# A change to a kernel

A Trainium2 kernel in raw Bass. Each change is traced through the code before it is run; then its result is given, and at the end why.

## The inputs

The reference program's inputs, by name, type and shape:

~~~text
x: float32 [16, 512, 128]
adj: float32 [512, 512]
L0_gnn_Wg0: float32 [128, 128]
L0_gnn_bg0: float32 [128]
L0_gnn_Wg1: float32 [128, 128]
L0_gnn_bg1: float32 [128]
L0_gnn_Wih: float32 [4, 512, 128]
L0_gnn_Whh: float32 [4, 512, 128]
L0_gnn_bih: float32 [4, 512]
L0_gnn_bhh: float32 [4, 512]
L1_gnn_W1: float32 [128, 128]
L1_gnn_b1: float32 [128]
L1_gnn_W2: float32 [128, 128]
L1_gnn_b2: float32 [128]
~~~

## The kernel

This version passes the check below. Parts that the changes do not touch are left out, as marked.

~~~python
from contextlib import ExitStack
import concourse.bass as bass
from concourse import mybir
ALU = mybir.AluOpType
ACT = mybir.ActivationFunctionType
F32 = mybir.dt.float32
U32 = mybir.dt.uint32
I32 = mybir.dt.int32
AX = mybir.AxisListType
P = 128
N = 512
NT = N // P
LS = 16
B = 16
D = 128
GROUPS = B // NT
LB = N // LS
SWEEPS = 36
STEPS = N - 2
DEFLATION_ROUNDS = 3
ROOT_STEPS = 10
LEVELS = [32, 64, 128, 256, 512]
NB = 16
def lstm_shape(p):
    nb = (1, 2, 2, 4)[p - 1]
    return nb, N // p, nb * (N // p), B // nb // 2
def folded(n):
    return P <= n < N
# ... lines 29 to 45 left out
PRODS, ASKS = job_counts()
def program(nc, x, adj, wg0, bg0, wg1, bg1, wih, whh, bih, bhh, w1, b1, w2, b2, out):
    with ExitStack() as ctx:
        def sb(name, shape, dt=F32):
            return ctx.enter_context(nc.sbuf_tensor(name, shape, dt))
        def sem(name):
            return ctx.enter_context(nc.semaphore(name))
        bank = [ctx.enter_context(nc.psum_tensor(f"bank{i}", [P, N], F32)) for i in range(8)]
        lapw = sb("lapw", [P, NT, N + P]); lap = lapw[:, :, 0:N]; pan = lapw[:, :, N:].rearrange("p t (q j s) -> p t q j s", q=4, s=2)
        ident = sb("ident", [P, P]); pick = sb("pick", [P, 32])
        ones = sb("ones", [P, N])
# ... lines 57 to 61 left out
        swap = sb("swap", [P, NT, NB, 2]); panx = sb("panx", [2 * NB, 2, N])
        pair = sb("pair", [P, N, 2]); vyrow = sb("vyrow", [P, N]); scrow = sb("scrow", [P, N]); gated = sb("gated", [P, 2]); inv = sb("inv", [P, 2])
        yz = sb("yz", [P, NT, 32 + 2 * NB]); tz = sb("tz", [P, NT, 1 + 2 * NB]); xn = sb("xn", [P, 4]); sq = sb("sq", [P, 2, NT])
        a1 = sb("a1", [P, NT]); ycol = sb("ycol", [P, NT]); pcol = sb("pcol", [P, NT])
        bm = sb("bm", [P, NT]); ats = sb("ats", [P, NT]); w0 = sb("w0", [P, NT]); jcol = sb("jcol", [P, 3, NT]); xp = sb("xp", [P, 2]); ts = sb("ts", [P, 8])
        tail = sb("tail", [P, N])
        vrow = sb("vrow", [P, N])
        shift = sb("shift", [P, 2])
        junk = sb("junk", [P, N])
        vcols = sb("vcols", [P, NT, N])
        diag_row = sb("diag_row", [P, N])
        off_row = sb("off_row", [P, N])
        tau_row = sb("tau_row", [P, N])
        sc = sb("sc", [P, 32])
        c4 = sb("c4", [P, 32])
# ... lines 77 to 86 left out
        vt, vt2, mix, pole_gap = hid[:, 0:4, :], hid[:, 4:8, :], hid[:, 8:12, :], hid[:, 12:16, :]
        acols, gate_row = mix, vrow
# ... lines 89 to 92 left out
        ltm = sb("ltm", [P, NT, N]); onehot = sb("onehot", [P, NT, N])
# ... lines 94 to 105 left out
        dval = nc.dram_tensor("dval", (N,), F32, kind="Internal").ap()
# ... lines 107 to 119 left out
        dve_link = sem("dve_link")
        pre_ops = sem("pre_ops"); pre_prods = sem("pre_prods"); sqrt_in = sem("sqrt_in"); sqrt_out = sem("sqrt_out")
        a_ready = sem("a_ready"); norm_in = sem("norm_in"); tail_link = sem("tail_link"); tail_in = sem("tail_in"); tail_ps = sem("tail_ps"); v2_ready = sem("v2_ready"); edge_ready = sem("edge_ready"); p_ready = sem("p_ready"); w0_ready = sem("w0_ready"); norm_ps = sem("norm_ps"); norm_root = sem("norm_root"); rowz_ps = sem("rowz_ps")
        y_done = sem("y_done"); x_ready = sem("x_ready"); vy_ps = sem("vy_ps"); vy_saved = sem("vy_saved"); x2_ready = sem("x2_ready"); vp_ps = sem("vp_ps")
        w_ready = sem("w_ready"); w2_ready = sem("w2_ready"); panx_ps = sem("panx_ps"); panx_sb = sem("panx_sb"); update_ps = sem("update_ps"); updated = sem("updated")
# ... lines 125 to 159 left out
        def _(pool):
# ... lines 161 to 168 left out
            def link(ins):
                n[0] += 1
                ins.then_inc(pool_link, 1)
                pool.wait_ge(pool_link, n[0])
# ... lines 173 to 182 left out
            for k in range(STEPS):
                t0 = (k + 1) // P
                pool.wait_ge(a_ready, k + 1)
                if k:
                    pool.wait_ge(tail_ps, k)
                pool.tensor_tensor(sq[:, 0, t0:], acols[:, t0:, k], ltm[:, t0:, k + 1], ALU.mult).then_inc(tail_link, 1)
                linked += 1
                pool.wait_ge(tail_link, linked)
                if t0 == NT - 1:
                    pool.tensor_tensor(xn[:, 2:3], sq[:, 0, t0:], sq[:, 0, t0:], ALU.mult).then_inc(tail_in, 1)
                else:
                    pool.tensor_tensor(sq[:, 1, t0:], sq[:, 0, t0:], sq[:, 0, t0:], ALU.mult).then_inc(tail_link, 1)
                    linked += 1
                    for t in range(t0 + 1, NT - 1):
                        pool.wait_ge(tail_link, linked)
                        pool.tensor_tensor(sq[:, 1, t:t + 1], sq[:, 1, t:t + 1], sq[:, 1, t - 1:t], ALU.add).then_inc(tail_link, 1)
                        linked += 1
                    pool.wait_ge(tail_link, linked)
                    pool.tensor_tensor(xn[:, 2:3], sq[:, 1, NT - 1:], sq[:, 1, NT - 2:NT - 1], ALU.add).then_inc(tail_in, 1)
# ... lines 202 to 217 left out
        def _(act):
# ... lines 219 to 267 left out
            for k in range(STEPS):
                t0, j = (k + 1) // P, k % NB
                T = NT - t0
                act.wait_ge(norm_ps, k + 1)
                act.activation(ts[:, 0:1], bank[0][:, 0:1], ACT.Sqrt).then_inc(norm_root, 1)
                if k:
                    act.wait_ge(w_ready, k)
                    act.activation(swap[:, t0:, (k - 1) % NB, 1], pan[:, t0:, 0, (k - 1) % NB, 0], ACT.Copy).then_inc(w2_ready, 1)
                if j == 0 and k:
                    act.wait_ge(panx_ps, k // NB)
                    act.activation(panx[:, 0, t0 * P:], bank[1][0:2 * NB, t0 * P:], ACT.Copy)
                    act.activation(panx[:, 1, t0 * P:], bank[2][0:2 * NB, t0 * P:], ACT.Copy).then_inc(panx_sb, 1)
                    act.wait_ge(updated, k // NB)
                act.activation(tz[:, t0:, 0], lap[:, t0:, k + 1], ACT.Copy).then_inc(edge_ready, 1)
                act.wait_ge(x_ready, k + 1)
                act.activation(swap[:, t0:, j, 0], vcols[:, t0:, k], ACT.Copy)
                act.activation(pan[:, t0:, :, j, 1], vcols[:, t0:, k].unsqueeze(2).to_broadcast([P, T, 4]), ACT.Copy).then_inc(v2_ready, 1)
                act.wait_ge(p_ready, k + 1)
                act.activation(w0[:, t0:], pcol[:, t0:], ACT.Copy, scale=tau_row[:, k:k + 1]).then_inc(w0_ready, 1)
                act.wait_ge(a_ready, k + 2)
                act.activation(vyrow[:, k:k + 1], bank[3][:, 0:1], ACT.Copy).then_inc(vy_saved, 1)
            act.wait_ge(w_ready, STEPS)
            act.activation(swap[:, NT - 1:, (STEPS - 1) % NB, 1], pan[:, NT - 1:, 0, (STEPS - 1) % NB, 0], ACT.Copy).then_inc(w2_ready, 1)
            act.activation(tz[:, NT - 1:, 0], lap[:, NT - 1:, N - 1], ACT.Copy).then_inc(edge_ready, 1)
            for w in range(SWEEPS):
                act.wait_ge(root_in, 3 * w + 1)
# ... lines 294 to 298 left out
            def copy_vt(lv, n, job, dst):
                act.wait_ge(dc_prods, PRODS[lv, job])
                W = max(n, P)
                for t in range(NT):
                    g = t * P // W * W
                    m = act.activation(dst[:, t, g:g + W], bank[4 + t][:, 0:W], ACT.Copy)
                m.then_inc(vt_copied, 1)
            for lv, n in enumerate(LEVELS):
                F = N if n == N else n if folded(n) else NT * n
# ... lines 308 to 318 left out
                W = max(n, P)
# ... lines 320 to 337 left out
        def _(pe):
# ... lines 339 to 419 left out
            def unit(k):
                return ident[:, (k + 1) % P:(k + 1) % P + 1].to_broadcast([P, P])
            for k in range(STEPS):
                t0, j = (k + 1) // P, k % NB
                T, c0 = NT - t0, t0 * P
                pe.wait_ge(norm_in, 2 * (k + 1))
                pe.matmul(bank[0][:, 0:2], ones[:, 0:P], xn[:, 0:2], start=True, stop=True).then_inc(norm_ps, 1)
                if k:
                    pe.wait_ge(w_ready, k)
                    pe.wait_ge(v2_ready, k)
                if j == 0 and k:
                    pe.wait_ge(w2_ready, k)
                    for t in range(t0, NT):
                        pe.transpose(bank[1][0:2 * NB, t * P:(t + 1) * P], lapw[:, t, N:N + 2 * NB], ident[:])
# ... lines 434 to 436 left out
                    for t in range(t0, NT):
                        pe.matmul(bank[4 + t][:, c0:], panx[:, 0, t * P:(t + 1) * P], panx[:, 1, c0:], start=True, stop=True).then_inc(update_ps, 1)
                    pe.wait_ge(updated, k // NB)
                for t in range(t0, NT):
                    strips = lapw[:, t, c0:].rearrange("p (u q i) -> p u q i", q=4, i=32)
# ... lines 442 to 447 left out
                if k:
                    pe.wait_ge(vy_saved, k)
                pe.wait_ge(tail_in, k + 1)
                pe.matmul(bank[4][:, 0:1], ones[:, 0:P], xn[:, 2:3], start=True, stop=True).then_inc(tail_ps, 1)
                pe.wait_ge(x_ready, k + 1)
                pe.matmul(bank[3][:, 0:1], ones[:, 0:P], xp[:, 0:1], start=True, stop=True).then_inc(vy_ps, 1)
                pe.wait_ge(x2_ready, k + 1)
                pe.matmul(bank[2][:, 4 * NB:4 * NB + 1], ones[:, 0:P], xp[:, 1:2], start=True, stop=True).then_inc(vp_ps, 1)
            j = STEPS % NB
            pe.wait_ge(w_ready, STEPS)
            pe.wait_ge(v2_ready, STEPS)
            pe.matmul(bank[2][:, 0:2 * j], unit(STEPS), lapw[:, NT - 1, N:N + 2 * j], start=True, stop=True).then_inc(rowz_ps, 1)
            pe.wait_ge(diag_in, 1)
            for t in range(NT):
                pe.matmul(bank[0][:, t * P:(t + 1) * P], ones[:, 0:P], diag[:, t, :], start=True, stop=True)
# ... lines 463 to 472 left out
                def spread(seeds, into, job):
                    pe.wait_ge(dc_ops, ASKS[lv, job])
                    w = min(n, P)
                    for t in range(NT):
                        m = pe.matmul(into[:, t * w:(t + 1) * w], mask, seeds[:, t, 0:w], start=True, stop=True)
                    m.then_inc(dc_prods, 1)
                def fold(seeds, into, job):
                    if not folded(n):
                        return spread(seeds, into, job)
                    pe.wait_ge(dc_ops, ASKS[lv, job])
                    win = win128 if n == P else win256
                    top = P - every
                    for u in range(wt):
                        for g in range(groups):
                            m = pe.matmul(into[:, u * P:(u + 1) * P], win[:, top - g * every:top - g * every + P], seeds[:, g * wt + u, 0:P],
                                          start=(g == 0), stop=(g == groups - 1))
                    m.then_inc(dc_prods, 1)
                def move(job):
                    pe.wait_ge(dc_ops, ASKS[lv, job])
                    for mt in range(NT):
                        g = mt // wt * wt
                        for kt in range(g, g + wt):
                            m = pe.matmul(bank[1][:, 4 * mt:4 * mt + 4], ga[:, kt, (mt - g) * P:(mt - g + 1) * P], cols[:, 0:4, kt],
                                          start=(kt == g), stop=(kt == g + wt - 1))
                    m.then_inc(dc_prods, 1)
                def turn(by, src, at):
                    if at:
                        pe.wait_ge(vt_copied, at)
                    for mt in range(NT):
                        g = mt // wt * wt
                        for kt in range(g, g + wt):
                            m = pe.matmul(bank[4 + mt][:, 0:W], by[:, kt, (mt - g) * P:(mt - g + 1) * P], src[:, kt, g * P:g * P + W],
                                          start=(kt == g), stop=(kt == g + wt - 1))
                    m.then_inc(dc_prods, 1)
# ... lines 507 to 559 left out
            def go():
                n[0] += 1
                pe.wait_ge(bt_ops, n[0])
# ... lines 563 to 628 left out
        def _(dve):
            V = nc.vector
            cnt = [0]
            def link(ins):
                cnt[0] += 1
                ins.then_inc(dve_link, 1)
                dve.wait_ge(dve_link, cnt[0])
# ... lines 636 to 650 left out
            for p in range(1, 5):
                nb, nw, cols_, its = lstm_shape(p)
                L = 2 * (p - 1)
                with dve.Fori(0, its) as i:
                    n = [0]
                    def lk(ins):
                        n[0] += 1
                        ins.then_inc(dve_link, 1)
                        dve.wait_ge(dve_link, i * L + (base + n[0]))
# ... lines 660 to 681 left out
            def normalise(G, first, ready, used):
                base = cnt[0]
                with dve.Fori(0, GROUPS) as i:
                    n = [0]
                    def lk(ins):
                        n[0] += 1
                        ins.then_inc(dve_link, 1)
                        dve.wait_ge(dve_link, i * LNL + (base + n[0]))
                    LNL = first(i, lk, n)
# ... lines 691 to 723 left out
            def add_hidden(i, lk, n):
                for j in range(NT):
                    dve.wait_ge(back_ps, 4 * i + (j + 1))
                    r = xs[:, bass.ds(4 * i + j, 1), :, :].rearrange("p b t d -> p (b t d)")
                    V.tensor_tensor(gb[:, j, :], r, bank[j][:], ALU.add).then_inc(back_used, 1)
                dve.wait_ge(back_used, 4 * i + 4)
                return 4 * NT + 2
# ... lines 731 to 791 left out
            V.memset(pair[:], 0.0)
            link(V.memset(scrow[:], 0.0))
            steps = [0]
            def put(ins):
                steps[0] += 1
                ins.then_inc(tri_link, 1)
                return steps[0]
            def after(at):
                dve.wait_ge(tri_link, at)
            bcol_ = pole_gap
            V.tensor_copy(bcol_[:, :, 0], lap[:, :, 0])
            V.tensor_tensor(acols[:, :, 0], lap[:, :, 0], ltm[:, :, 0], ALU.mult).then_inc(a_ready, 1)
            def norms(k):
                t0, e = (k + 1) // P, (k + 1) % P
                a = acols[:, t0:, k]
                dve.wait_ge(a_ready, k + 1)
                V.tensor_tensor(xn[:, 1:2], acols[:, t0, k:k + 1], ident[:, e:e + 1], ALU.mult).then_inc(norm_in, 1)
                V.tensor_tensor_reduce(jcol[:, 0, t0:], a, a, 1.0, 1e-32, ALU.mult, ALU.add, xn[:, 0:1]).then_inc(norm_in, 1)
            norms(0)
            adds = 0
            rowz = 0
            def panel_rows(row, j, T):
                return row[:, 0:2 * j].unsqueeze(1).to_broadcast([P, T, 2 * j])
            def panel_cols(j, t0):
                return swap[:, t0:, 0:j, :].rearrange("p t j s -> p t (j s)")
            for k in range(STEPS):
                t0, j = (k + 1) // P, k % NB
                T, c0 = NT - t0, t0 * P
                v, a_ = vcols[:, t0:, k], acols[:, t0:, k]
# ... lines 821 to 826 left out
                dve.wait_ge(norm_root, k + 1)
                put(V.reciprocal(ts[:, 3:4], ts[:, 0:1]))
                a = put(V.tensor_scalar(ts[:, 1:2], bank[0][:, 1:2], 0.0, 0.5, ALU.is_ge, ALU.subtract))
                after(a)
                a = put(V.tensor_scalar(ts[:, 4:5], ts[:, 3:4], bank[0][:, 0:1], ts[:, 0:1], ALU.mult, ALU.add))
                after(a)
                a = put(V.tensor_tensor(pair[:, k, 0:1], ts[:, 4:5], ts[:, 1:2], ALU.mult))
                b = put(V.scalar_tensor_tensor(pair[:, k, 1:2], ts[:, 4:5], ts[:, 1:2], bank[0][:, 1:2], ALU.mult, ALU.add))
                after(a)
                vdone = put(V.scalar_tensor_tensor(v, onehot[:, t0:, k + 1], pair[:, k, 0:1], a_, ALU.mult, ALU.add))
                after(b)
                put(V.reciprocal(inv[:], pair[:, k, :]))
                dve.wait_ge(y_done, k + 1)
                a = put(V.tensor_tensor(yz[:, t0:, 0:32], bank[1][:, 0:T * 32].rearrange("p (t i) -> p t i", i=32),
                                        pick[:].unsqueeze(1).to_broadcast([P, T, 32]), ALU.mult))
                if j:
                    dve.wait_ge(w2_ready, k)
                    dve.wait_ge(v2_ready, k)
                    a = put(V.tensor_tensor(yz[:, t0:, 32:32 + 2 * j], panel_cols(j, t0), panel_rows(bank[1][:, T * 32:T * 32 + 32], j, T), ALU.mult))
                    rowz += 1
                    dve.wait_ge(rowz_ps, rowz)
                    c = put(V.tensor_tensor(tz[:, t0:, 1:1 + 2 * j], panel_cols(j, t0), panel_rows(bank[2], j, T), ALU.mult))
                after(a)
                y = put(V.tensor_reduce(ycol[:, t0:], yz[:, t0:, 0:32 + 2 * j], AX.X, ALU.add))
                if j:
                    after(c)
                dve.wait_ge(edge_ready, k + 1)
                a1done = put(V.tensor_reduce(a1[:, t0:], tz[:, t0:, 0:1 + 2 * j], AX.X, ALU.add))
                after(max(y, vdone))
                V.tensor_tensor_reduce(jcol[:, 1, t0:], v, ycol[:, t0:], 1.0, 0.0, ALU.mult, ALU.add, xp[:, 0:1]).then_inc(x_ready, 1)
                dve.wait_ge(tail_ps, k + 1)
                g = put(V.tensor_scalar(gate_row[:, k:k + 1], bank[4][:, 0:1], 1e-24, -1.0, ALU.is_gt, ALU.mult))
                after(a1done)
                if k:
                    dve.wait_ge(w0_ready, k)
                p = put(V.scalar_tensor_tensor(pcol[:, t0:], a1[:, t0:], pair[:, k, 0:1], ycol[:, t0:], ALU.mult, ALU.add))
                after(g)
                g = put(V.tensor_scalar(gated[:], inv[:], gate_row[:, k:k + 1], None, ALU.mult))
                after(g)
                V.tensor_tensor(tau_row[:, k:k + 1], gated[:, 0:1], gated[:, 1:2], ALU.mult).then_inc(p_ready, 1)
                b = put(V.scalar_tensor_tensor(bcol_[:, t0:, k + 1], pcol[:, t0:], gated[:, 0:1], a1[:, t0:], ALU.mult, ALU.add))
                dve.wait_ge(p_ready, k + 1)
                c = put(V.tensor_scalar(scrow[:, k:k + 1], tau_row[:, k:k + 1], gated[:, 0:1], -1.0, ALU.mult, ALU.mult))
                after(b)
                b = put(V.tensor_tensor(bm[:, t0:], bcol_[:, t0:, k + 1], ltm[:, t0:, k + 1], ALU.mult))
                after(c)
                c = put(V.scalar_tensor_tensor(ats[:, t0:], a_, scrow[:, k:k + 1], ltm[:, t0:, k + 1], ALU.mult, ALU.mult))
                V.tensor_tensor_reduce(jcol[:, 2, t0:], v, pcol[:, t0:], 0.5, 0.0, ALU.mult, ALU.add, xp[:, 1:2]).then_inc(x2_ready, 1)
                after(c)
                dve.wait_ge(vy_ps, k + 1)
                V.scalar_tensor_tensor(acols[:, t0:, k + 1], ats[:, t0:], bank[3][:, 0:1], bm[:, t0:], ALU.mult, ALU.add).then_inc(a_ready, 1)
                dve.wait_ge(norm_ps, k + 1)
                if k + 1 < STEPS:
                    norms(k + 1)
                dve.wait_ge(vp_ps, k + 1)
                a = put(V.tensor_scalar(ts[:, 6:7], bank[2][:, 4 * NB:4 * NB + 1], tau_row[:, k:k + 1], tau_row[:, k:k + 1], ALU.mult, ALU.mult))
                after(a)
                dve.wait_ge(w0_ready, k + 1)
                V.scalar_tensor_tensor(pan[:, t0:, :, j, 0], v.unsqueeze(2).to_broadcast([P, T, 4]), ts[:, 6:7], w0[:, t0:].unsqueeze(2).to_broadcast([P, T, 4]),
                                       ALU.mult, ALU.subtract).then_inc(w_ready, 1)
            j = STEPS % NB
            dve.wait_ge(rowz_ps, rowz + 1)
            dve.wait_ge(w2_ready, STEPS)
            dve.wait_ge(edge_ready, STEPS + 1)
            after(put(V.tensor_tensor(tz[:, NT - 1:, 1:1 + 2 * j], panel_cols(j, NT - 1), panel_rows(bank[2], j, 1), ALU.mult)))
            after(put(V.tensor_reduce(bcol_[:, NT - 1:, N - 1], tz[:, NT - 1:, 0:1 + 2 * j], AX.X, ALU.add)))
            dve.wait_ge(a_ready, STEPS + 1)
            for t in range(NT):
                V.tensor_tensor_reduce(junk[:, t * P:(t + 1) * P], bcol_[:, t, t * P:(t + 1) * P], ident[:], 1.0, 0.0, ALU.mult, ALU.add, c4[:, t:t + 1])
# ... lines 896 to 898 left out
            for t in range(NT):
                V.tensor_scalar(diag[:, t, :], ident[:], c4[:, t:t + 1], None, ALU.mult)
                m = V.tensor_scalar(wide[:, t, :], ident[:], c4[:, 4 + t:5 + t], None, ALU.mult)
            m.then_inc(diag_in, 1)
            dve.wait_ge(vy_saved, STEPS)
            after(put(V.tensor_tensor(tail[:, 0:STEPS], vyrow[:, 0:STEPS], scrow[:, 0:STEPS], ALU.mult)))
            after(put(V.tensor_tensor(tail[:, 0:STEPS], tail[:, 0:STEPS], pair[:, 0:STEPS, 1], ALU.mult)))
# ... lines 906 to 908 left out
            link(V.tensor_tensor(junk[:, 0:STEPS], pair[:, 0:STEPS, 1], gate_row[:, 0:STEPS], ALU.mult))
            link(V.tensor_tensor(off_row[:, 0:STEPS], off_row[:, 0:STEPS], junk[:, 0:STEPS], ALU.add))
            link(V.tensor_tensor(diag_row[:, 1:STEPS + 1], diag_row[:, 1:STEPS + 1], tail[:, 0:STEPS], ALU.add))
# ... lines 912 to 978 left out
            M = LS - 1
            def mark(ins):
                cnt[0] += 1
                ins.then_inc(dve_link, 1)
                return cnt[0]
            def since(at):
                dve.wait_ge(dve_link, at)
            def L(i, n=1):
                return lq[:, i:i + n]
# ... lines 988 to 1149 left out
            def put(ins):
                cnt[0] += 1
                ins.then_inc(dve_link, 1)
                return cnt[0]
            def after(at):
                dve.wait_ge(dve_link, at)
            def ask(lv, job, ins):
                asked[0] += 1
                assert ASKS[lv, job] == asked[0], (lv, job)
                ins.then_inc(dc_ops, 1)
            def got(lv, job):
                dve.wait_ge(dc_prods, PRODS[lv, job])
            def C(i, t=None):
                return cols[:, i, :] if t is None else cols[:, i, t:t + 1]
            D_, Z_, LIVE, KEY, RHO, TOL = range(6)
            link(V.memset(rows[:], 0.0))
            for lv, n in enumerate(LEVELS):
# ... lines 1167 to 1171 left out
                F = N if n == N else n if folded(n) else NT * n
                FT = NT * n if narrow else N
# ... lines 1174 to 1177 left out
                def mat(tile):
                    if flat:
                        return tile[:, 0, 0:NT * n].rearrange("p (a b j) -> p a b j", b=1, j=n)
                    return tile[:, :, 0:n].rearrange("p (a b) j -> p a b j", b=wt)
                def mat_t(tile, t):
                    return tile[:, 0, t * n:(t + 1) * n] if flat else tile[:, t, 0:n]
                def colb(i):
                    return C(i).rearrange("p (a b) -> p a b", b=wt).unsqueeze(3).to_broadcast([P, groups, wt, n])
                def rowb(row):
                    return row.rearrange("p (a j) -> p a j", j=n).unsqueeze(2).to_broadcast([P, groups, wt, n])
                def row_t(row, t):
                    return row[:, t // wt * n:t // wt * n + n]
                def Q(i, shift=0):
                    return rows[:, i, 1 + shift:1 + shift + F]
                def T(i):
                    return rows[:, i, 1:1 + FT]
                def seed(col, seeds):
                    w = min(n, P)
                    e = em[:, 0, :] if narrow else ident[:]
                    return V.tensor_tensor(seeds[:, :, 0:w], e.unsqueeze(1).to_broadcast([P, NT, w]), C(col).unsqueeze(2).to_broadcast([P, NT, w]), ALU.mult)
                def full(src, dst):
                    k = P // n
                    return V.tensor_tensor(dst[:, :, 0:P].rearrange("p t (k j) -> p t k j", j=n),
                                           src[:, 0, 0:NT * n].rearrange("p (t j) -> p t j", j=n).unsqueeze(2).to_broadcast([P, NT, k, n]),
                                           blk[:, lv, 0:P:n].unsqueeze(1).unsqueeze(3).to_broadcast([P, NT, k, n]), ALU.mult)
# ... lines 1203 to 1219 left out
                def sorted_in(job):
                    got(lv, job)
                    link(V.tensor_copy(cols[:, 0:4, :], bank[1][:, 0:16].rearrange("p (t c) -> p c t", c=4)))
# ... lines 1223 to 1398 left out
                def distances(origin, off, first):
                    if n > P:
                        for t in tiles:
                            m = V.tensor_scalar(mat_t(mix, t), row_t(T(2), t), C(origin, t), C(off, t), ALU.subtract, ALU.subtract)
                        after(put(m))
                        return
                    if first:
                        link(V.tensor_tensor(mat(pole_gap), rowb(T(2)), colb(origin), ALU.subtract))
                    link(V.tensor_tensor(mat(mix), mat(pole_gap), colb(off), ALU.subtract))
                def invert():
                    if n <= P:
                        link(V.reciprocal(mat(mix), mat(mix)))
                        return mix
                    lo, hi = slice(0, n // 2), slice(n // 2, n)
                    link(V.tensor_tensor(dif[:, :, lo], mix[:, :, lo], mix[:, :, hi], ALU.mult))
                    link(V.reciprocal(dif[:, :, lo], dif[:, :, lo]))
                    V.tensor_tensor(pole_gap[:, :, lo], dif[:, :, lo], mix[:, :, hi], ALU.mult)
                    link(V.tensor_tensor(pole_gap[:, :, hi], dif[:, :, lo], mix[:, :, lo], ALU.mult))
                    return pole_gap
# ... lines 1418 to 1558 left out
            def step(ins):
                steps[0] += 1
                ins.then_inc(bt_ops, 1)
            got = [0]
            def result():
                got[0] += 1
                dve.wait_ge(bt_prods, got[0])
# ... lines 1566 to 1621 left out
INPUTS = ['x', 'adj', 'L0_gnn_Wg0', 'L0_gnn_bg0', 'L0_gnn_Wg1', 'L0_gnn_bg1', 'L0_gnn_Wih', 'L0_gnn_Whh', 'L0_gnn_bih', 'L0_gnn_bhh',
          'L1_gnn_W1', 'L1_gnn_b1', 'L1_gnn_W2', 'L1_gnn_b2']
def kernel(**inputs):
# ... lines 1625 to 1629 left out
    for name in INPUTS:
        a = np.ascontiguousarray(inputs[name])
        arrays[f"in_{name}"] = a
        args.append(nc.dram_tensor(f"in_{name}", a.shape, mybir.dt.from_np(a.dtype), kind="ExternalInput").ap())
    args.append(nc.dram_tensor("out_x", (16, 512, 128), F32, kind="ExternalOutput").ap())
# ... lines 1635 to 1638 left out
~~~

## The check

Each version is built for the chip and then run in the instruction-level simulator with its race detector on. The run must end, and the outputs must be finite and agree with the reference within bounds. A version can fail by a data race, a semaphore race, a deadlock, NaN or inf, wrong values, a read of memory that it has not written, or a refusal by the build. The simulator fills memory that was never written with NaN and refuses most reads of bytes that still belong to an earlier tile.

## Change 1, to the kernel above

~~~diff
--- before.py
+++ after.py
@@ -60,10 +60,11 @@
         pidxi = sb("pidxi", [P, 1], I32)
         fence = sb("fence", [P, 1])
         swap = sb("swap", [P, NT, NB, 2]); panx = sb("panx", [2 * NB, 2, N])
-        pair = sb("pair", [P, N, 2]); vyrow = sb("vyrow", [P, N]); scrow = sb("scrow", [P, N]); gated = sb("gated", [P, 2]); inv = sb("inv", [P, 2])
-        yz = sb("yz", [P, NT, 32 + 2 * NB]); tz = sb("tz", [P, NT, 1 + 2 * NB]); xn = sb("xn", [P, 4]); sq = sb("sq", [P, 2, NT])
-        a1 = sb("a1", [P, NT]); ycol = sb("ycol", [P, NT]); pcol = sb("pcol", [P, NT])
-        bm = sb("bm", [P, NT]); ats = sb("ats", [P, NT]); w0 = sb("w0", [P, NT]); jcol = sb("jcol", [P, 3, NT]); xp = sb("xp", [P, 2]); ts = sb("ts", [P, 8])
+        ends_row = sb("ends_row", [P, N, 2]); p_row = sb("p_row", [P, N]); cn_row = sb("cn_row", [P, N])
+        yz = sb("yz", [P, NT, 32 + 2 * NB]); tz = sb("tz", [P, NT, 1 + 2 * NB]);
+        ya = sb("ya", [P, NT, 2]); yam = sb("yam", [P, NT, 2]); pcol = sb("pcol", [P, NT]); nbcol = sb("nbcol", [P, NT]); w0 = sb("w0", [P, NT]); jcol = sb("jcol", [P, 3, NT])
+        al = sb("al", [P, 2]); coef = sb("coef", [P, 5]); root = sb("root", [P, 2]); wts = sb("wts", [P, 5]); th = sb("th", [P, 2]); zy = sb("zy", [P, 2]); xk = sb("xk", [P, 2])
+        xd = sb("xd", [P, 3]); ts = sb("ts", [P, 2])
         tail = sb("tail", [P, N])
         vrow = sb("vrow", [P, N])
         shift = sb("shift", [P, 2])
@@ -85,7 +86,7 @@
         zt = sb("zt", [LB, 4, LS]); pause = sb("pause", [LB, 1]); spare = sb("spare", [LB, 4]); zero = sb("zero", [LB, 1])
         hid = sb("hid", [P, B, N])
         vt, vt2, mix, pole_gap = hid[:, 0:4, :], hid[:, 4:8, :], hid[:, 8:12, :], hid[:, 12:16, :]
-        acols, gate_row = mix, vrow
+        acols = vcols
         xs = sb("xs", [P, B, NT, D]); ga = sb("ga", [P, NT, N]); gb = sb("gb", [P, NT, N])
         wg = sb("wg", [P, 4, D]); bias_rows = sb("bias_rows", [P, 3, N]); bcol = sb("bcol", [P, 2, 4, 4]); b1col = sb("b1col", [P, 1])
         stat = sb("stat", [P, 4, B * NT]); mean = sb("mean", [P, 2 * NT]); sums_ = sb("sums_", [P, 4 * NT]); pausep = sb("pausep", [P, 4])
@@ -119,8 +120,8 @@
         s_in = sem("s_in"); s_const = sem("s_const"); s_pool = sem("s_pool")
         dve_link = sem("dve_link")
         pre_ops = sem("pre_ops"); pre_prods = sem("pre_prods"); sqrt_in = sem("sqrt_in"); sqrt_out = sem("sqrt_out")
-        a_ready = sem("a_ready"); norm_in = sem("norm_in"); tail_link = sem("tail_link"); tail_in = sem("tail_in"); tail_ps = sem("tail_ps"); v2_ready = sem("v2_ready"); edge_ready = sem("edge_ready"); p_ready = sem("p_ready"); w0_ready = sem("w0_ready"); norm_ps = sem("norm_ps"); norm_root = sem("norm_root"); rowz_ps = sem("rowz_ps")
-        y_done = sem("y_done"); x_ready = sem("x_ready"); vy_ps = sem("vy_ps"); vy_saved = sem("vy_saved"); x2_ready = sem("x2_ready"); vp_ps = sem("vp_ps")
+        a_ready = sem("a_ready"); am_ready = sem("am_ready"); al_ready = sem("al_ready"); coef_link = sem("coef_link"); coef_ready = sem("coef_ready"); v2_ready = sem("v2_ready"); edge_ready = sem("edge_ready"); p_ready = sem("p_ready"); w0_ready = sem("w0_ready"); norm_root = sem("norm_root"); rowz_ps = sem("rowz_ps")
+        y_done = sem("y_done"); x_ready = sem("x_ready"); vy_ps = sem("vy_ps"); vy_saved = sem("vy_saved");
         w_ready = sem("w_ready"); w2_ready = sem("w2_ready"); panx_ps = sem("panx_ps"); panx_sb = sem("panx_sb"); update_ps = sem("update_ps"); updated = sem("updated")
         tri_link = sem("tri_link"); diag_in = sem("diag_in"); diag_ps = sem("diag_ps"); s_out = sem("s_out")
         block = ctx.enter_context(nc.Block())
@@ -181,24 +182,28 @@
             pool.memset(spare[:, 0:1], 0.0).then_inc(vt_clear, 1)
             linked = 0
             for k in range(STEPS):
-                t0 = (k + 1) // P
+                t0, j = (k + 1) // P, k % NB
+                T = NT - t0
+                if k == 0:
+                    pool.wait_ge(a_ready, 1)
+                else:
+                    pool.wait_ge(y_done, k)
+                if j == 0 and k:
+                    pool.wait_ge(panx_ps, k // NB)
+                pool.tensor_copy(pan[:, t0:, :, j, 0], onehot[:, t0:, k + 1].unsqueeze(2).to_broadcast([P, T, 4])).then_inc(am_ready, 1)
                 pool.wait_ge(a_ready, k + 1)
-                if k:
-                    pool.wait_ge(tail_ps, k)
-                pool.tensor_tensor(sq[:, 0, t0:], acols[:, t0:, k], ltm[:, t0:, k + 1], ALU.mult).then_inc(tail_link, 1)
-                linked += 1
-                pool.wait_ge(tail_link, linked)
-                if t0 == NT - 1:
-                    pool.tensor_tensor(xn[:, 2:3], sq[:, 0, t0:], sq[:, 0, t0:], ALU.mult).then_inc(tail_in, 1)
-                else:
-                    pool.tensor_tensor(sq[:, 1, t0:], sq[:, 0, t0:], sq[:, 0, t0:], ALU.mult).then_inc(tail_link, 1)
-                    linked += 1
-                    for t in range(t0 + 1, NT - 1):
-                        pool.wait_ge(tail_link, linked)
-                        pool.tensor_tensor(sq[:, 1, t:t + 1], sq[:, 1, t:t + 1], sq[:, 1, t - 1:t], ALU.add).then_inc(tail_link, 1)
-                        linked += 1
-                    pool.wait_ge(tail_link, linked)
-                    pool.tensor_tensor(xn[:, 2:3], sq[:, 1, NT - 1:], sq[:, 1, NT - 2:NT - 1], ALU.add).then_inc(tail_in, 1)
+                pool.tensor_tensor(pan[:, t0:, :, j, 1], acols[:, t0:, k].unsqueeze(2).to_broadcast([P, T, 4]),
+                                   ltm[:, t0:, k + 1].unsqueeze(2).to_broadcast([P, T, 4]), ALU.mult).then_inc(am_ready, 1)
+                pool.wait_ge(al_ready, k + 1)
+                pool.tensor_scalar(coef[:, 0:1], al[:, 0:1], 0.0, 0.5, ALU.is_ge, ALU.subtract).then_inc(coef_ready, 1)
+                pool.tensor_scalar(coef[:, 1:2], al[:, 0:1], al[:, 0:1], al[:, 1:2], ALU.mult, ALU.add).then_inc(coef_link, 1)
+                pool.wait_ge(coef_link, linked + 1)
+                pool.wait_ge(coef_ready, 3 * k + 1)
+                pool.tensor_tensor(coef[:, 2:3], coef[:, 1:2], coef[:, 0:1], ALU.mult).then_inc(coef_ready, 1)
+                pool.tensor_scalar(coef[:, 3:4], al[:, 1:2], 1e-24, 1e37, ALU.is_le, ALU.mult).then_inc(coef_link, 1)
+                linked += 2
+                pool.wait_ge(coef_link, linked)
+                pool.tensor_tensor(coef[:, 4:5], coef[:, 3:4], coef[:, 1:2], ALU.add).then_inc(coef_ready, 1)
             pool.memset(spare[:, 1:2], 0.0).then_inc(rot_used, 1)
             pool.memset(spare[:, 2:3], 0.0).then_inc(rot_used, 1)
             for w in range(SWEEPS):
@@ -267,27 +272,26 @@
             act.activation(disrow[:], degrow[:], ACT.Sqrt).then_inc(sqrt_out, 1)
             for k in range(STEPS):
                 t0, j = (k + 1) // P, k % NB
-                T = NT - t0
-                act.wait_ge(norm_ps, k + 1)
-                act.activation(ts[:, 0:1], bank[0][:, 0:1], ACT.Sqrt).then_inc(norm_root, 1)
-                if k:
-                    act.wait_ge(w_ready, k)
-                    act.activation(swap[:, t0:, (k - 1) % NB, 1], pan[:, t0:, 0, (k - 1) % NB, 0], ACT.Copy).then_inc(w2_ready, 1)
                 if j == 0 and k:
                     act.wait_ge(panx_ps, k // NB)
                     act.activation(panx[:, 0, t0 * P:], bank[1][0:2 * NB, t0 * P:], ACT.Copy)
                     act.activation(panx[:, 1, t0 * P:], bank[2][0:2 * NB, t0 * P:], ACT.Copy).then_inc(panx_sb, 1)
                     act.wait_ge(updated, k // NB)
                 act.activation(tz[:, t0:, 0], lap[:, t0:, k + 1], ACT.Copy).then_inc(edge_ready, 1)
-                act.wait_ge(x_ready, k + 1)
-                act.activation(swap[:, t0:, j, 0], vcols[:, t0:, k], ACT.Copy)
-                act.activation(pan[:, t0:, :, j, 1], vcols[:, t0:, k].unsqueeze(2).to_broadcast([P, T, 4]), ACT.Copy).then_inc(v2_ready, 1)
-                act.wait_ge(p_ready, k + 1)
-                act.activation(w0[:, t0:], pcol[:, t0:], ACT.Copy, scale=tau_row[:, k:k + 1]).then_inc(w0_ready, 1)
-                act.wait_ge(a_ready, k + 2)
-                act.activation(vyrow[:, k:k + 1], bank[3][:, 0:1], ACT.Copy).then_inc(vy_saved, 1)
-            act.wait_ge(w_ready, STEPS)
-            act.activation(swap[:, NT - 1:, (STEPS - 1) % NB, 1], pan[:, NT - 1:, 0, (STEPS - 1) % NB, 0], ACT.Copy).then_inc(w2_ready, 1)
+                act.wait_ge(am_ready, 2 * k + 2)
+                act.activation(swap[:, t0:, j, 0], pan[:, t0:, 0, j, 1], ACT.Copy).then_inc(v2_ready, 1)
+                act.wait_ge(al_ready, k + 1)
+                act.activation(root[:, 0:1], al[:, 0:1], ACT.Sqrt, scale=al[:, 0:1], bias=al[:, 1:2]).then_inc(norm_root, 1)
+                act.wait_ge(norm_root, 2 * k + 1)
+                act.wait_ge(coef_ready, 3 * k + 1)
+                act.activation(root[:, 1:2], coef[:, 0:1], ACT.Copy, scale=root[:, 0:1]).then_inc(norm_root, 1)
+                act.wait_ge(p_ready, 2 * k + 2)
+                act.activation(w0[:, t0:], pcol[:, t0:], ACT.Copy, scale=th[:, 0:1]).then_inc(w0_ready, 1)
+                act.activation(p_row[:, k:k + 1], wts[:, 0:1], ACT.Copy)
+                act.activation(tau_row[:, k:k + 1], th[:, 0:1], ACT.Copy)
+                act.wait_ge(w_ready, k + 1)
+                act.activation(swap[:, t0:, j, 1], pan[:, t0:, 0, j, 0], ACT.Copy).then_inc(w2_ready, 1)
+                act.activation(ends_row[:, k, :], bank[3][:, 0:3:2], ACT.Copy).then_inc(vy_saved, 1)
             act.activation(tz[:, NT - 1:, 0], lap[:, NT - 1:, N - 1], ACT.Copy).then_inc(edge_ready, 1)
             for w in range(SWEEPS):
                 act.wait_ge(root_in, 3 * w + 1)
@@ -422,13 +426,11 @@
             for k in range(STEPS):
                 t0, j = (k + 1) // P, k % NB
                 T, c0 = NT - t0, t0 * P
-                pe.wait_ge(norm_in, 2 * (k + 1))
-                pe.matmul(bank[0][:, 0:2], ones[:, 0:P], xn[:, 0:2], start=True, stop=True).then_inc(norm_ps, 1)
                 if k:
                     pe.wait_ge(w_ready, k)
-                    pe.wait_ge(v2_ready, k)
                 if j == 0 and k:
                     pe.wait_ge(w2_ready, k)
+                    pe.wait_ge(v2_ready, k)
                     for t in range(t0, NT):
                         pe.transpose(bank[1][0:2 * NB, t * P:(t + 1) * P], lapw[:, t, N:N + 2 * NB], ident[:])
                         m = pe.transpose(bank[2][0:2 * NB, t * P:(t + 1) * P], swap[:, t, :, :].rearrange("p j s -> p (j s)"), ident[:])
@@ -437,6 +439,8 @@
                     for t in range(t0, NT):
                         pe.matmul(bank[4 + t][:, c0:], panx[:, 0, t * P:(t + 1) * P], panx[:, 1, c0:], start=True, stop=True).then_inc(update_ps, 1)
                     pe.wait_ge(updated, k // NB)
+                pe.wait_ge(a_ready, k + 1)
+                pe.wait_ge(am_ready, 2 * k + 2)
                 for t in range(t0, NT):
                     strips = lapw[:, t, c0:].rearrange("p (u q i) -> p u q i", q=4, i=32)
                     for q in range(4):
@@ -447,15 +451,10 @@
                     pe.matmul(bank[2][:, 0:2 * j], unit(k), lapw[:, t0, N:N + 2 * j], start=True, stop=True).then_inc(rowz_ps, 1)
                 if k:
                     pe.wait_ge(vy_saved, k)
-                pe.wait_ge(tail_in, k + 1)
-                pe.matmul(bank[4][:, 0:1], ones[:, 0:P], xn[:, 2:3], start=True, stop=True).then_inc(tail_ps, 1)
-                pe.wait_ge(x_ready, k + 1)
-                pe.matmul(bank[3][:, 0:1], ones[:, 0:P], xp[:, 0:1], start=True, stop=True).then_inc(vy_ps, 1)
-                pe.wait_ge(x2_ready, k + 1)
-                pe.matmul(bank[2][:, 4 * NB:4 * NB + 1], ones[:, 0:P], xp[:, 1:2], start=True, stop=True).then_inc(vp_ps, 1)
+                pe.wait_ge(x_ready, 2 * k + 2)
+                pe.matmul(bank[3][:, 0:3], ones[:, 0:P], xd[:], start=True, stop=True).then_inc(vy_ps, 1)
             j = STEPS % NB
             pe.wait_ge(w_ready, STEPS)
-            pe.wait_ge(v2_ready, STEPS)
             pe.matmul(bank[2][:, 0:2 * j], unit(STEPS), lapw[:, NT - 1, N:N + 2 * j], start=True, stop=True).then_inc(rowz_ps, 1)
             pe.wait_ge(diag_in, 1)
             for t in range(NT):
@@ -789,8 +788,9 @@
                 link(V.tensor_tensor(pick[:], pick[:], ident[:, 32 * q:32 * q + 32], ALU.add))
             V.memset(lapw[:, :, N:], 0.0)
             V.memset(swap[:], 0.0)
-            V.memset(pair[:], 0.0)
-            link(V.memset(scrow[:], 0.0))
+            V.memset(p_row[:], 0.0)
+            V.memset(wts[:, 1:2], 2.0)
+            link(V.memset(wts[:, 3:4], 1.0))
             steps = [0]
             def put(ins):
                 steps[0] += 1
@@ -798,16 +798,8 @@
                 return steps[0]
             def after(at):
                 dve.wait_ge(tri_link, at)
-            bcol_ = pole_gap
-            V.tensor_copy(bcol_[:, :, 0], lap[:, :, 0])
+            V.tensor_tensor(c4[:, 8:9], lap[:, 0, 0:1], ident[:, 0:1], ALU.mult)
             V.tensor_tensor(acols[:, :, 0], lap[:, :, 0], ltm[:, :, 0], ALU.mult).then_inc(a_ready, 1)
-            def norms(k):
-                t0, e = (k + 1) // P, (k + 1) % P
-                a = acols[:, t0:, k]
-                dve.wait_ge(a_ready, k + 1)
-                V.tensor_tensor(xn[:, 1:2], acols[:, t0, k:k + 1], ident[:, e:e + 1], ALU.mult).then_inc(norm_in, 1)
-                V.tensor_tensor_reduce(jcol[:, 0, t0:], a, a, 1.0, 1e-32, ALU.mult, ALU.add, xn[:, 0:1]).then_inc(norm_in, 1)
-            norms(0)
             adds = 0
             rowz = 0
             def panel_rows(row, j, T):
@@ -816,99 +808,105 @@
                 return swap[:, t0:, 0:j, :].rearrange("p t j s -> p t (j s)")
             for k in range(STEPS):
                 t0, j = (k + 1) // P, k % NB
-                T, c0 = NT - t0, t0 * P
-                v, a_ = vcols[:, t0:, k], acols[:, t0:, k]
+                T, c0, e = NT - t0, t0 * P, (k + 1) % P
+                a_, here = acols[:, t0:, k], T * 32 + 2 * j
                 if j == 0 and k:
                     for t in range(t0, NT):
                         adds += 1
                         dve.wait_ge(update_ps, adds)
                         m = V.tensor_tensor(lap[:, t, c0:], lap[:, t, c0:], bank[4 + t][:, c0:], ALU.add)
                     m.then_inc(updated, 1)
-                dve.wait_ge(norm_root, k + 1)
-                put(V.reciprocal(ts[:, 3:4], ts[:, 0:1]))
-                a = put(V.tensor_scalar(ts[:, 1:2], bank[0][:, 1:2], 0.0, 0.5, ALU.is_ge, ALU.subtract))
-                after(a)
-                a = put(V.tensor_scalar(ts[:, 4:5], ts[:, 3:4], bank[0][:, 0:1], ts[:, 0:1], ALU.mult, ALU.add))
-                after(a)
-                a = put(V.tensor_tensor(pair[:, k, 0:1], ts[:, 4:5], ts[:, 1:2], ALU.mult))
-                b = put(V.scalar_tensor_tensor(pair[:, k, 1:2], ts[:, 4:5], ts[:, 1:2], bank[0][:, 1:2], ALU.mult, ALU.add))
-                after(a)
-                vdone = put(V.scalar_tensor_tensor(v, onehot[:, t0:, k + 1], pair[:, k, 0:1], a_, ALU.mult, ALU.add))
-                after(b)
-                put(V.reciprocal(inv[:], pair[:, k, :]))
                 dve.wait_ge(y_done, k + 1)
+                V.tensor_scalar(al[:], bank[1][:, here:here + 2], 1e-36, None, ALU.add).then_inc(al_ready, 1)
                 a = put(V.tensor_tensor(yz[:, t0:, 0:32], bank[1][:, 0:T * 32].rearrange("p (t i) -> p t i", i=32),
                                         pick[:].unsqueeze(1).to_broadcast([P, T, 32]), ALU.mult))
                 if j:
                     dve.wait_ge(w2_ready, k)
-                    dve.wait_ge(v2_ready, k)
                     a = put(V.tensor_tensor(yz[:, t0:, 32:32 + 2 * j], panel_cols(j, t0), panel_rows(bank[1][:, T * 32:T * 32 + 32], j, T), ALU.mult))
+                after(a)
+                y = put(V.tensor_reduce(ya[:, t0:, 1], yz[:, t0:, 0:32 + 2 * j], AX.X, ALU.add))
+                dve.wait_ge(edge_ready, k + 1)
+                if j:
                     rowz += 1
                     dve.wait_ge(rowz_ps, rowz)
-                    c = put(V.tensor_tensor(tz[:, t0:, 1:1 + 2 * j], panel_cols(j, t0), panel_rows(bank[2], j, T), ALU.mult))
-                after(a)
-                y = put(V.tensor_reduce(ycol[:, t0:], yz[:, t0:, 0:32 + 2 * j], AX.X, ALU.add))
-                if j:
-                    after(c)
-                dve.wait_ge(edge_ready, k + 1)
-                a1done = put(V.tensor_reduce(a1[:, t0:], tz[:, t0:, 0:1 + 2 * j], AX.X, ALU.add))
-                after(max(y, vdone))
-                V.tensor_tensor_reduce(jcol[:, 1, t0:], v, ycol[:, t0:], 1.0, 0.0, ALU.mult, ALU.add, xp[:, 0:1]).then_inc(x_ready, 1)
-                dve.wait_ge(tail_ps, k + 1)
-                g = put(V.tensor_scalar(gate_row[:, k:k + 1], bank[4][:, 0:1], 1e-24, -1.0, ALU.is_gt, ALU.mult))
+                    after(put(V.tensor_tensor(tz[:, t0:, 1:1 + 2 * j], panel_cols(j, t0), panel_rows(bank[2], j, T), ALU.mult)))
+                a1done = put(V.tensor_reduce(ya[:, t0:, 0], tz[:, t0:, 0:1 + 2 * j], AX.X, ALU.add))
+                after(y)
+                V.tensor_tensor_reduce(jcol[:, 0, t0:], a_, ya[:, t0:, 1], 1.0, 0.0, ALU.mult, ALU.add, xd[:, 2:3]).then_inc(x_ready, 1)
+                dve.wait_ge(norm_root, 2 * k + 1)
+                r = put(V.reciprocal(ts[:, 0:1], root[:, 0:1]))
                 after(a1done)
+                V.tensor_tensor(xd[:, 0:2], ya[:, t0, :], ident[:, e:e + 1].to_broadcast([P, 2]), ALU.mult).then_inc(x_ready, 1)
+                dve.wait_ge(norm_root, 2 * k + 2)
+                dve.wait_ge(coef_ready, 3 * k + 2)
+                after(r)
+                p = put(V.tensor_scalar(wts[:, 0:1], ts[:, 0:1], coef[:, 2:3], root[:, 1:2], ALU.mult, ALU.add))
+                dve.wait_ge(coef_ready, 3 * k + 3)
+                c = put(V.reciprocal(cn_row[:, k:k + 1], coef[:, 4:5]))
+                after(p)
+                q = put(V.tensor_scalar(ts[:, 1:2], al[:, 0:1], wts[:, 0:1], coef[:, 4:5], ALU.mult, ALU.add))
+                m = put(V.tensor_tensor(yam[:, t0:, :], ya[:, t0:, :], ltm[:, t0:, k + 1].unsqueeze(2).to_broadcast([P, T, 2]), ALU.mult))
+                after(c)
+                g = put(V.tensor_tensor(wts[:, 2:5:2], wts[:, 0:1].to_broadcast([P, 2]), cn_row[:, k:k + 1].to_broadcast([P, 2]), ALU.mult))
+                after(q)
+                V.reciprocal(th[:, 0:1], ts[:, 1:2]).then_inc(p_ready, 1)
+                after(m)
                 if k:
                     dve.wait_ge(w0_ready, k)
-                p = put(V.scalar_tensor_tensor(pcol[:, t0:], a1[:, t0:], pair[:, k, 0:1], ycol[:, t0:], ALU.mult, ALU.add))
+                V.scalar_tensor_tensor(pcol[:, t0:], yam[:, t0:, 0], wts[:, 0:1], yam[:, t0:, 1], ALU.mult, ALU.add).then_inc(p_ready, 1)
+                dve.wait_ge(p_ready, 2 * k + 1)
+                h = put(V.tensor_scalar(th[:, 1:2], th[:, 0:1], th[:, 0:1], wts[:, 0:1], ALU.mult, ALU.mult))
+                dve.wait_ge(p_ready, 2 * k + 2)
                 after(g)
-                g = put(V.tensor_scalar(gated[:], inv[:], gate_row[:, k:k + 1], None, ALU.mult))
-                after(g)
-                V.tensor_tensor(tau_row[:, k:k + 1], gated[:, 0:1], gated[:, 1:2], ALU.mult).then_inc(p_ready, 1)
-                b = put(V.scalar_tensor_tensor(bcol_[:, t0:, k + 1], pcol[:, t0:], gated[:, 0:1], a1[:, t0:], ALU.mult, ALU.add))
-                dve.wait_ge(p_ready, k + 1)
-                c = put(V.tensor_scalar(scrow[:, k:k + 1], tau_row[:, k:k + 1], gated[:, 0:1], -1.0, ALU.mult, ALU.mult))
-                after(b)
-                b = put(V.tensor_tensor(bm[:, t0:], bcol_[:, t0:, k + 1], ltm[:, t0:, k + 1], ALU.mult))
-                after(c)
-                c = put(V.scalar_tensor_tensor(ats[:, t0:], a_, scrow[:, k:k + 1], ltm[:, t0:, k + 1], ALU.mult, ALU.mult))
-                V.tensor_tensor_reduce(jcol[:, 2, t0:], v, pcol[:, t0:], 0.5, 0.0, ALU.mult, ALU.add, xp[:, 1:2]).then_inc(x2_ready, 1)
-                after(c)
+                b = put(V.scalar_tensor_tensor(nbcol[:, t0:], pcol[:, t0:], wts[:, 4:5], yam[:, t0:, 0], ALU.mult, ALU.subtract))
                 dve.wait_ge(vy_ps, k + 1)
-                V.scalar_tensor_tensor(acols[:, t0:, k + 1], ats[:, t0:], bank[3][:, 0:1], bm[:, t0:], ALU.mult, ALU.add).then_inc(a_ready, 1)
-                dve.wait_ge(norm_ps, k + 1)
-                if k + 1 < STEPS:
-                    norms(k + 1)
-                dve.wait_ge(vp_ps, k + 1)
-                a = put(V.tensor_scalar(ts[:, 6:7], bank[2][:, 4 * NB:4 * NB + 1], tau_row[:, k:k + 1], tau_row[:, k:k + 1], ALU.mult, ALU.mult))
-                after(a)
+                V.tensor_tensor_reduce(jcol[:, 1, 0:2], bank[3][:, 1:3], wts[:, 3:5], 1.0, 0.0, ALU.mult, ALU.add, zy[:, 0:1])
+                z = put(V.tensor_tensor_reduce(jcol[:, 2, 0:3], bank[3][:, 0:3], wts[:, 0:3], 0.5, 0.0, ALU.mult, ALU.add, zy[:, 1:2]))
+                after(max(z, h, b))
+                x = put(V.tensor_tensor(xk[:], zy[:], th[:], ALU.mult))
+                after(x)
+                am = pan[:, t0:, 0, j, 1]
+                V.scalar_tensor_tensor(acols[:, t0:, k + 1], am, xk[:, 0:1], nbcol[:, t0:], ALU.mult, ALU.subtract).then_inc(a_ready, 1)
                 dve.wait_ge(w0_ready, k + 1)
-                V.scalar_tensor_tensor(pan[:, t0:, :, j, 0], v.unsqueeze(2).to_broadcast([P, T, 4]), ts[:, 6:7], w0[:, t0:].unsqueeze(2).to_broadcast([P, T, 4]),
+                V.scalar_tensor_tensor(pan[:, t0:, :, j, 0], am.unsqueeze(2).to_broadcast([P, T, 4]), xk[:, 1:2], w0[:, t0:].unsqueeze(2).to_broadcast([P, T, 4]),
                                        ALU.mult, ALU.subtract).then_inc(w_ready, 1)
             j = STEPS % NB
             dve.wait_ge(rowz_ps, rowz + 1)
             dve.wait_ge(w2_ready, STEPS)
             dve.wait_ge(edge_ready, STEPS + 1)
             after(put(V.tensor_tensor(tz[:, NT - 1:, 1:1 + 2 * j], panel_cols(j, NT - 1), panel_rows(bank[2], j, 1), ALU.mult)))
-            after(put(V.tensor_reduce(bcol_[:, NT - 1:, N - 1], tz[:, NT - 1:, 0:1 + 2 * j], AX.X, ALU.add)))
+            after(put(V.tensor_reduce(ya[:, NT - 1, 0:1], tz[:, NT - 1, 0:1 + 2 * j], AX.X, ALU.add)))
+            V.tensor_tensor(c4[:, 9:10], ya[:, NT - 1, 0:1], ident[:, P - 1:P], ALU.mult)
             dve.wait_ge(a_ready, STEPS + 1)
             for t in range(NT):
-                V.tensor_tensor_reduce(junk[:, t * P:(t + 1) * P], bcol_[:, t, t * P:(t + 1) * P], ident[:], 1.0, 0.0, ALU.mult, ALU.add, c4[:, t:t + 1])
                 lo = 1 if t == 0 else 0
                 m = V.tensor_tensor_reduce(tail[:, t * P:(t + 1) * P - lo], acols[:, t, t * P - 1 + lo:(t + 1) * P - 1], ident[:, lo:], 1.0, 0.0, ALU.mult, ALU.add, c4[:, 4 + t:5 + t])
             after(put(m))
-            for t in range(NT):
-                V.tensor_scalar(diag[:, t, :], ident[:], c4[:, t:t + 1], None, ALU.mult)
+            V.memset(diag[:], 0.0)
+            for t in range(NT):
                 m = V.tensor_scalar(wide[:, t, :], ident[:], c4[:, 4 + t:5 + t], None, ALU.mult)
-            m.then_inc(diag_in, 1)
+            after(put(m))
+            V.tensor_copy(diag[:, 0, 0:1], c4[:, 8:9])
+            V.tensor_copy(diag[:, NT - 1, P - 1:P], c4[:, 9:10]).then_inc(diag_in, 1)
             dve.wait_ge(vy_saved, STEPS)
-            after(put(V.tensor_tensor(tail[:, 0:STEPS], vyrow[:, 0:STEPS], scrow[:, 0:STEPS], ALU.mult)))
-            after(put(V.tensor_tensor(tail[:, 0:STEPS], tail[:, 0:STEPS], pair[:, 0:STEPS, 1], ALU.mult)))
+            use, live_ = slice(0, STEPS), junk[:, 0:STEPS]
+            after(put(V.tensor_scalar(live_, cn_row[:, use], 1e-30, None, ALU.is_gt)))
+            after(put(V.tensor_tensor(vrow[:, use], cn_row[:, use], ends_row[:, use, 1], ALU.mult)))
             dve.wait_ge(diag_ps, 1)
             link(V.tensor_copy(diag_row[:], bank[0][:]))
             link(V.tensor_copy(off_row[:, 0:N - 1], bank[1][:, 1:N]))
-            link(V.tensor_tensor(junk[:, 0:STEPS], pair[:, 0:STEPS, 1], gate_row[:, 0:STEPS], ALU.mult))
-            link(V.tensor_tensor(off_row[:, 0:STEPS], off_row[:, 0:STEPS], junk[:, 0:STEPS], ALU.add))
-            link(V.tensor_tensor(diag_row[:, 1:STEPS + 1], diag_row[:, 1:STEPS + 1], tail[:, 0:STEPS], ALU.add))
+            link(V.tensor_tensor(tail[:, use], off_row[:, use], live_, ALU.mult))
+            link(V.tensor_tensor(off_row[:, use], off_row[:, use], tail[:, use], ALU.subtract))
+            link(V.tensor_tensor(tail[:, use], p_row[:, use], live_, ALU.mult))
+            link(V.tensor_tensor(off_row[:, use], off_row[:, use], tail[:, use], ALU.subtract))
+            link(V.tensor_scalar(live_, live_, -1.0, 1.0, ALU.mult, ALU.add))
+            link(V.tensor_tensor(tail[:, use], ends_row[:, use, 0], live_, ALU.mult))
+            link(V.tensor_tensor(diag_row[:, 1:STEPS + 1], vrow[:, use], tail[:, use], ALU.add))
+            for t in range(NT):
+                lo = 1 if t == 0 else 0
+                band = slice(t * P - 1 + lo, (t + 1) * P - 1)
+                link(V.tensor_tensor(tail[:, t * P:(t + 1) * P - lo], ident[:, lo:], p_row[:, band], ALU.mult))
+                link(V.tensor_tensor(vcols[:, t, band], vcols[:, t, band], tail[:, t * P:(t + 1) * P - lo], ALU.add))
             link(V.tensor_scalar(tail[:], diag_row[:], 1.0, None, ALU.add))
             V.tensor_reduce(sc[:, 0:1], tail[:], AX.X, ALU.max, apply_absolute_value=True)
             link(V.tensor_reduce(sc[:, 1:2], off_row[:], AX.X, ALU.max, apply_absolute_value=True))
~~~

### Trace

**Step 1. Hunks in order.**
- Buffers: `pair`, `vyrow`, `scrow`, `xn`, `sq`, `xp` and others go; `ends_row`, `p_row`, `cn_row`, `ya`, `yam`, `nbcol`, `al`, `coef`, `root`, `wts`, `th`, `zy`, `xk`, `xd` come.
- `acols` now aliases `vcols`.
- Semaphores: `am_ready`, `al_ready`, `coef_link`, `coef_ready` added; `norm_in`, `tail_*`, `norm_ps`, `x2_ready`, `vp_ps` removed.
- Pool loop: writes `pan[..., j, 0]`, `pan[..., j, 1]`, `coef[:, 0:5]`.
- ACT loop: writes `swap`, `root`, `w0`, `p_row`, `tau_row`, `ends_row` from `bank[3]`.
- PE loop: bank[0], bank[4] and vp matmuls go; waits on `a_ready`, `am_ready`; one matmul into `bank[3][:, 0:3]`.
- DVE set-up: memsets of `p_row`, `wts`; `c4[:, 8:9]`.
- DVE loop and tail rewritten.

**Step 2. Counts.** Per trip `am_ready`, `norm_root`, `x_ready` and `p_ready` rise by 2, `coef_ready` by 3, `coef_link` by 2. Each has one incrementing engine. At k=0 the waits are am 2, norm_root 1 and 2, coef_ready 1, 2, 3; at k=509 they are 1020, 1019 and 1020, 1528 to 1530. `linked + 1` and then `linked` give 1, 2 at k=0 and 3, 4 at k=1. The counts agree.

**Step 3. Is there a cycle?** Trip k runs: `a_ready` k+1, Pool `am_ready` 2k+2, PE strips and `y_done`, DVE `al_ready`, Pool `coef` and ACT `root`, DVE `x_ready`, PE `vy_ps`, DVE `a_ready` k+2. ACT's `w0_ready` needs `p_ready` 2k+2, which DVE posts before `dve.wait_ge(w0_ready, k + 1)`. At k=16 Pool waits `panx_ps` 1, which PE posts after `w2_ready` 16 and `v2_ready` 16, both posted by ACT in trip 15. No wait points backward.

**Step 4. `pan` slot 0 is now written twice per trip.** Pool writes the one-hot, PE reads it in the strips, DVE overwrites it with w. DVE's write follows `dve.wait_ge(y_done, k + 1)`, which closes the PE read. The instruction that posts `y_done` is in the left-out lines.
At k=16 Pool rewrites slot 0 after `panx_ps` 1, so the transposes are done. At k=17 Pool writes slot 1 after `y_done` 17. Does the rowz matmul of trip 16 read it? It is absent at j=0. At k=18 the rowz matmul of trip 17 reads `lapw[:, t0, N:N + 2]`, slot 0 only, while Pool writes slot 2. The ranges are disjoint.
Pool's write of slot j in trip k against ACT's read of that slot 16 trips earlier is ordered through `w2_ready` and `panx_ps`.

**Step 5. bank[3].** ACT reads `bank[3][:, 0:3:2]` after `act.wait_ge(w_ready, k + 1)`. DVE's two reads of the bank end before `after(max(z, h, b))`, which precedes the `w_ready` post, so ACT and DVE never share the bank. PE's next write follows `pe.wait_ge(vy_saved, k)`. Each DVE op has one PSUM tensor input. This closes.

**Step 6. Small buffers reused across trips.**
- `al`: DVE rewrites it after `y_done` k+2. ACT's read is covered by `norm_root` 2k+1; Pool's reads by `coef_ready` 3k+3, whose instruction follows `coef_link`.
- `root[:, 0:1]`: rewritten after `al_ready` k+2, posted after `after(r)` and the `norm_root` 2k+2 wait.
- `coef`: DVE's reads `p`, `c`, `q` are all waited on before the next `al_ready`.
- `xd`: PE's read is covered by `dve.wait_ge(vy_ps, k + 1)`.
- `zy[:, 0:1]`: its writer has no increment; the wait is on `z`, the next DVE op. The Trainium skill, "VectorE: DVE Perf Modes", says a semaphore or one intervening DVE op removes the stale read, and both stand here.

**Step 7. `wts[:, 0:1]` and `th[:, 0:1]` read by ACT.** ACT's trip k ends:
`act.activation(w0...).then_inc(w0_ready, 1)`, then `p_row` from `wts[:, 0:1]`, then `tau_row` from `th[:, 0:1]`, both without increments, then the `w2_ready` copy and the `vy_saved` copy.
DVE rewrites `wts[:, 0:1]` at `p` and `th[:, 0:1]` at the reciprocal of trip k+1. `w0_ready` is posted before the two reads and cannot cover them. What later ACT increment does DVE wait for? With j nonzero it waits `w2_ready`. At j=0 (k+1=16) it does not, but `dve.wait_ge(norm_root, 2 * k + 1)` and `2 * k + 2` of the new trip precede `p`, and those increments come from later ACT instructions on a strict FIFO queue. Both writes are therefore behind the reads.
Are the reads behind the writes of trip k? `p_ready` 2k+2 comes from `pcol`, issued after `after(p)` and after the `th` reciprocal's post 2k+1. Ordered.

**Step 8. `swap` and `tz`.** The removed `dve.wait_ge(v2_ready, k)` is replaced in effect by `w2_ready` k, posted later by ACT in trip k-1. ACT's `tz[:, t0:, 0]` write in trip k+1 follows `w_ready` k+1, after `a1done`. ACT's write of `swap` slot 0 at k=16 follows `panx_ps` 1 and `updated` 1. DVE's `tz[:, t0:, 1:]` write follows the prior `after(a1done)`. Nothing is open.

**Step 9. Tail, same-engine neighbours.** `c4[:, 9:10]` is written after a waited reduce; `after(put(m))` follows. `V.memset(diag[:], 0.0)` is followed by four `wide` ops and `after(put(m))` before the two copies into `diag`. `tail` is written by the reduces, waited on, then reused through `link`. All are closed.

**Step 10. Unwritten bytes under the alias.** The tail reduce reads `acols[:, t, t*P-1+lo:(t+1)*P-1]`. Column c≥1 is written in trip c-1 for tiles from t0 = c//128. For t=1 the columns are 127..254: column 127 has t0=0, columns 128..254 have t0=1, so tile 1 is written. For t=3, columns 383..510: column 510 is written in trip 509 with t0=3. `p_row[:, 510]` is the memset zero. `cn_row`, `ends_row` and `tau_row` are written for 0..509 and the printed reads use that slice. `wts[:, 1]` and `wts[:, 3]` are set once. Column 510 of `vcols` is newly nonzero; its later readers are left out.

**Step 11. Operands.** Pool touches SBUF only. `coef[:, 1:2]` uses two fp32 pointer scalars. The Sqrt takes pointer scale and bias, and computes sqrt(alpha² + al1). With `here = T*32 + 2j`, the largest read is T=4, j=15: columns 158..159 of bank[1], the last two of the 32 panel columns. They hold a·onehot and a·am if each strip q reads its own one of the four `pan` copies; those matmuls are left out.

**Step 12. Values.** Let N = alpha² + s, R = sqrt(N), c0 = ±0.5. Then wts0 = N·c0/R + c0·R = sign·R, and th0 = 1/(alpha·wts0 + N) = tau. The panel holds am in place of v; the two differ only in row k+1, which later columns no longer use below the diagonal. Diagonal entry k+1 is `cn`·(a·y) = aᵀAa/N, and the off-diagonal becomes alpha − alpha − p = −sign·R. In the gated case s ≤ 1e-24, `coef4` = 1e37, `cn` = 1e-37 fails `is_gt 1e-30`, and alpha and `ends_row[..., 0]` are kept. The 1e-36 keeps R positive: R = 1e-18, reciprocal 1e18, finite. The band loop adds p at row c+1, restoring v.

**Step 13. Weighing.** No printed line yields a certain fault. The riskiest new access is ACT's unsignalled read of `wts[:, 0:1]` and `th[:, 0:1]` against DVE's next write, closed by `dve.wait_ge(norm_root, 2 * k + 2)`. Residual risk lies in accuracy and in left-out readers of `vcols`. The forecast is a pass.

Verdict before the run: it passes the check (chance of passing: 62 in 100).

### Result

The version failed with a data race.

~~~text
RaceCondition: Single-core race (core 0)
WRITE(lapw) without proper synchronization with prior op READ(lapw) which is Activation instruction #420, but this WRITE is only synchronized with Activation instructions through #419.
Prior Instruction I-9965 : ACT Activation out=[dt.float32@tz_set:[[132, 128], [33, 4]]] in=[dt.float32@lapw_set+1:[[2560, 128], [640, 4]], 0, 1, 0] func=ActivationFunctionType.Copy  update:S[edge_ready]++1
Current Instruction I-29515 : DVE TensorScalarPtr wait:S[dve_link]>=131 out=[dt.float32@lapw_set:[[2560, 128], [1, 512]]] in=[dt.float32@lapw_set:[[2560, 128], [1, 512]], -1] op0=AluOpType.mult reverse0=False op1=AluOpType.bypass reverse1=False apply_transpose=False is_tensor_scalar_addr=False is_scalar_tensor_tensor=False is_tensor_tensor_scan=False negate_second_output=False  update:S[dve_link]++1
~~~

## Trying a fix

The message pairs an ACT Copy, #420, with a later-numbered DVE multiply by -1 of tile 0 of `lapw`; DVE is synchronized with ACT only through #419. The ACT output is four `tz` tiles, its input starts at `lapw_set+1`, and it posts `edge_ready`: this is the copy of `lap[:, t0:, k + 1]` at k=0. The DVE write waits on `dve_link`, so it likely belongs to the left-out construction of `lap`. The change removed `act.wait_ge(norm_ps, k + 1)`, which followed `a_ready` 1 through `norms(0)` and PE. With `if j == 0 and k` skipped, nothing now holds the first edge copy. It needs an order after the finished `lap`; `a_ready` k+1 supplies it directly. Pool and PE already have that wait at k=0, and ACT's other reads follow `am_ready` or later posts.

~~~diff
--- before.py
+++ after.py
@@ -278,4 +278,5 @@
                     act.activation(panx[:, 1, t0 * P:], bank[2][0:2 * NB, t0 * P:], ACT.Copy).then_inc(panx_sb, 1)
                     act.wait_ge(updated, k // NB)
+                act.wait_ge(a_ready, k + 1)
                 act.activation(tz[:, t0:, 0], lap[:, t0:, k + 1], ACT.Copy).then_inc(edge_ready, 1)
                 act.wait_ge(am_ready, 2 * k + 2)
~~~

At k=0 DVE posts `a_ready` 1 after its `lap` set-up, so the copy reads finished values. Later, `a_ready` k+1 precedes `w_ready` k, which ACT has already awaited; no cycle arises, and DVE alone increments `a_ready` in order. No count or buffer changes. The race stopped the run early, so a second fault may remain: left-out readers of `vcols`, column 510, or accuracy of the new recurrence. The printed synchronization otherwise closes, so a pass is more likely than not. Chance of passing: 80 in 100.

The patched version passed the check.

The run confirms the cure: with `act.wait_ge(a_ready, k + 1)` before the copy, no race or further fault shows in the simulator; the patched version was not run on a chip. From trip 1 on the wait adds no order, since ACT has already awaited `w_ready` k, so `if k == 0` would do. That I-29515 belongs to the set-up rests on left-out lines.

## Why change 1 failed

The rule comes from the Trainium skill, "Trainium Architecture — The Big Picture": engines run in parallel and are ordered only by semaphores. Before the change, `norm_ps` 1 stood at the head of ACT's trip 0 and carried that order for the copy's source, though its name speaks only of the norm.

A chip would be harmed too (not run): nothing holds ACT back, so `tz[:, :, 0]` could take column 1 before DVE finishes it.

The trace in hindsight. Step 8 went wrong: "ACT's `tz[:, t0:, 0]` write in trip k+1 follows `w_ready` k+1, after `a1done`" and "Nothing is open." The first sentence is true and the second is false: the step checked only the copy's destination, and only from trip 1 on. No step asked who writes the source `lap[:, t0:, k + 1]` before trip 0.

Step 1 lists `norm_ps` as removed, but no step listed what it ordered. The same diff gives Pool `pool.wait_ge(a_ready, 1)` at k=0 and PE `pe.wait_ge(a_ready, k + 1)`, while ACT gets nothing before its copy.

Step 13 is false too: "No printed line yields a certain fault" overlooks the printed copy that has no wait before it in trip 0. Step 6 holds on `zy[:, 0:1]`: `z` stands between its writer and `x`, `x` waits for `z`, and the patched version keeps these lines. The counts in steps 2, 10 and 11 recount correctly.

To carry over. When a change deletes a wait, find every access that it ordered, not only the one its name speaks of. For a wait in a loop, also run trip 0 with the `and k` branches off. Check that each read there of something another engine wrote during set-up still has a semaphore chain back to that write.
